# A change to a kernel

A Trainium2 kernel in raw Bass. Each change is traced through the code before it is run; then its result is given, and at the end why.

## The inputs

From the reference program:

~~~python
kernel_name = 'mk_conv_seq_d2_conv_nchw96_679cf8'
~~~

The reference program's inputs, by name, type and shape:

~~~text
x: float32 [32, 96, 56, 56]
L0_conv_conv_w: float32 [96, 1, 7, 7]
L0_conv_conv_b: float32 [96]
L0_conv_ln_g: float32 [96]
L0_conv_ln_b: float32 [96]
L0_conv_w1: float32 [96, 384]
L0_conv_b1: float32 [384]
L0_conv_w2: float32 [384, 96]
L0_conv_b2: float32 [96]
L0_conv_layer_scale: float32 [96, 1, 1]
L1_conv_conv_w: float32 [96, 1, 5, 5]
L1_conv_conv_b: float32 [96]
L1_conv_x_proj_w: float32 [14, 96]
L1_conv_dt_w: float32 [96, 6]
L1_conv_dt_b: float32 [96]
L1_conv_A_logs: float32 [96, 4]
L1_conv_Ds: float32 [96]
~~~

## The kernel

This version passes the check below. Parts that the changes do not touch are left out, as marked.

~~~python
from contextlib import ExitStack
import numpy as np
import concourse.bass as bass
from concourse import mybir
F32 = mybir.dt.float32
F32R = mybir.dt.float32r
ALU = mybir.AluOpType
ACT = mybir.ActivationFunctionType
AX_X = mybir.AxisListType.X
ds = bass.ds
IMAGES, C, H, W = 32, 96, 56, 56
L = H * W
GI = 4
GROUPS = IMAGES // GI
ROWS = 2
TOK = ROWS * W
IMG_BLK = H // ROWS
BLOCKS = GI * IMG_BLK
BLKS = 4
BT = BLKS * TOK
BANDS = L // BT
UNITS = GI * BANDS
BANK = 512
CQ = 4
QUNITS = C // CQ
TW = 4
K1, PAD1 = 7, 3
COLS1 = W + 2 * PAD1
WIN1 = ROWS * COLS1
KT1 = (ROWS + K1 - 1) // ROWS
NWIN1 = (H + 2 * PAD1) // ROWS
TURNS1 = -(-NWIN1 // TW)
SLOTS1 = 6
FF = 4 * C
FT = FF // 128
FS = 2
LN_EPS = 1e-5
CHUNK = 7
CHUNKS = BLOCKS // CHUNK
HELD = 2
K2, PAD2 = 5, 2
COLS2 = W + 2 * PAD2
WIN2 = ROWS * COLS2
KT2 = (ROWS + K2 - 1) // ROWS
NWIN2 = (H + 2 * PAD2) // ROWS
CB = 32
CBS = C // CB
TURNS2 = 2
TW2 = NWIN2 // TURNS2
SLOTS2 = 3
HALVES = 2
SLABS = 3
AHEAD = 5
ZSTEPS = 3
U_SLOTS = 3
U_AHEAD = U_SLOTS
H_SLOTS = 6
Y_LAG = 2
Z_SLOTS = 2
DA_SLOTS = 7
DA_LEAD = 5
Y_SLOTS = 2
N, R = 4, 6
EPS = 1e-9
LOG_EPS = float(np.log(np.float32(EPS)))
TILES = GI * C // 128
STEPS = TILES * N
DT0 = 2 * N * GI
ONE = DT0 + GI * R
XD = ONE + 1
assert (BANDS * STEPS) % DA_SLOTS == 0 and (BANDS * STEPS) % H_SLOTS == 0
assert TILES == CBS and GI * CB == 128
def window_copy(win, ps_stage, n):
    i, part = n // TURNS1, n % TURNS1
    a, z = part * TW, min((part + 1) * TW, NWIN1)
    return (win[:, :, i, a:z].rearrange("p c w -> p w c"),
            ps_stage[n % 2][0:WIN1, 0:(z - a) * C].rearrange("p (w c) -> p w c", c=C))
def layer0(nc, groups, x, t1, consts, x1):
    xrow = x.rearrange("b c h w -> (b c) (h w)")
    ximg = x.rearrange("b c h w -> (b c) h w")
    with ExitStack() as ctx:
        def sb(name, shape, dt=F32):
            return ctx.enter_context(nc.sbuf_tensor(name, shape, dt))
        def pb(name):
            return ctx.enter_context(nc.psum_tensor(name, [128, BANK], F32))
        def sem(name):
            return ctx.enter_context(nc.semaphore(name))
        ident = sb("ident1", [128, 128])
        w1 = sb("w1", [C, FF])
        w1_part = [sb(f"w1_{part}", [C, FF], F32R) for part in ("high", "low")]
        w2 = sb("w2", [128, FT, C])
        w2_part = [sb(f"w2_{part}", [128, FS, C], F32R) for part in ("high", "low")]
        b1 = sb("b1", [128, FT])
        b2 = sb("b2", [C, 1])
        gain = sb("gain", [C, 1])
        shift = sb("shift", [C, 1])
        scale_col = sb("scale_col", [C, 1])
        scale_row = sb("scale_row", [128, C])
        bias_row = sb("bias_row", [TOK, C])
        xpad = sb("xpad", [C, H + 2 * PAD1, COLS1])
        win = sb("win", [WIN1, C, GI, NWIN1])
        taps = [sb(f"taps1_{i}", [128, CQ, KT1, TOK]) for i in range(SLOTS1)]
        conv = sb("conv1", [TOK, BLOCKS, C])
# ... lines 104 to 167 left out
        def staged(k):
            return conv[0:C, :, :].rearrange("p b c -> p (b c)")[:, (k - 1) * L:k * L]
        BORDERS = 4
        TURNS = GI * TURNS1
        TURN = {BANDS * (i - 1) + 3 + k: i * TURNS1 + 2 * k for i in range(1, GI) for k in range(TURNS1 // 2)}
        PREPARED = 5
        last = groups - 1
        HELD_UNITS = range(UNITS - HELD, UNITS)
        @block.sync
        def _(sp):
            c = consts
            loads = [(ident[:, :], c["ident"]), (w1[:, :], c["w1"]),
                     (w2[:, :, :], c["w2"].rearrange("(t p) c -> p t c", p=128)),
                     (b1[:, :], c["b1"]),
# ... lines 182 to 187 left out
            def load_image(f, i):
                sp.dma_start(xpad[:, PAD1:PAD1 + H, PAD1:PAD1 + W],
                             ximg[ds((f * GI + i) * C, C), :, :]).then_inc(xpad_ready, 16)
            def load_taps(q):
                slot = q % SLOTS1
                sp.dma_start(taps[slot][:, :, :, :], t1[q]).then_inc(taps_ready[slot], 16)
            def load_xres(f, u):
                sp.dma_start(xres[u % 2][:, :],
                             xrow[ds((f * GI + u // BANDS) * C, C), (u % BANDS) * BT:(u % BANDS + 1) * BT]
                             ).then_inc(xres_ready[u % 2], 16)
            sp.dma_start(*loads[0]).then_inc(ident_in, 16)
            sp.wait_ge(xpad_zero, BORDERS)
            load_image(0, 0)
            for k in range(1, GI):
                sp.dma_start(staged(k), xrow[k * C:(k + 1) * C, :]).then_inc(staged_in, 16)
            load_taps(0)
            for dst, src in loads[1:]:
                sp.dma_start(dst, src).then_inc(consts_in, 16)
            for q in range(1, SLOTS1):
                load_taps(q)
            load_xres(0, 0)
            load_xres(0, 1)
            def next_image(f):
                sp.wait_ge(win_turned, f * TURNS)
                load_image(f, 0)
            def conv_taps(g, more):
                for q in range(QUNITS):
                    if more or q + SLOTS1 < QUNITS:
                        sp.wait_ge(conv_done, g * QUNITS + q + 1)
                        load_taps((q + SLOTS1) % QUNITS)
            def unit(g, u, more):
                if more and (u == 0 or u % BANDS == BANDS - 1) and (u + 1) // BANDS + 1 < GI:
                    i = (u + 1) // BANDS + 1
                    sp.wait_ge(win_turned, (g + 1) * TURNS + TURNS1 * i)
                    load_image(g + 1, i)
                sp.wait_ge(x1_done, g * UNITS + u + 1)
                sp.dma_start(x1[ds((g * GI + u // BANDS) * C, C), (u % BANDS) * BT:(u % BANDS + 1) * BT],
                             x1o[u % 2][:, :]).then_inc(x1_stored[u % 2], 16)
                if u + 2 < UNITS:
                    load_xres(g, u + 2)
                elif more:
                    load_xres(g + 1, u + 2 - UNITS)
            def group(g, after):
                for u in range(UNITS - HELD):
                    unit(g, u, True)
                if after:
                    next_image(g + 2)
                conv_taps(g + 1, after)
                for u in HELD_UNITS:
                    unit(g, u, True)
            assert last > 1
            next_image(1)
# ... lines 240 to 243 left out
            for u in range(UNITS):
                unit(last, u, False)
            for p in range(2):
                sp.wait_ge(x1_stored[p], 16 * (groups * UNITS // 2 + 1))
        @block.gpsimd
        def _(pool):
# ... lines 250 to 253 left out
            def rstd(g, c):
                pool.wait_ge(ln_var_ready, g * CHUNKS + c + 1)
                nc.gpsimd.tensor_tensor(ln_rstd[c % 2][:, :], ln_var[c % 2][:, :], minus_half[:, :],
                                        ALU.pow).then_inc(rstd_ready, 1)
            def h_low_part(g, u):
                for t in range(FS):
                    pool.wait_ge(h_high_ready, (g * UNITS + u) * FS + t + 1)
                    nc.gpsimd.tensor_tensor(h_low[u % 2][:, t, :], act_h[u % 2][:, t, :], h_high[u % 2][:, t, :],
                                            ALU.subtract).then_inc(h_low_ready[t], 1)
            def unit(g, u):
                h_low_part(g, u)
                for c, step in ln_at[u]:
                    if step == 4:
                        rstd(g, c)
            def group(g):
                for u in range(UNITS - HELD):
                    unit(g, u)
                for c, u in enumerate(HELD_UNITS):
                    unit(g, u)
                    rstd(g + 1, c)
            rstd(0, 0)
# ... lines 275 to 277 left out
            for u in range(UNITS):
                unit(last, u)
        @block.vector
        def _(dve):
# ... lines 282 to 302 left out
            def keep_windows(f, n):
                dve.wait_ge(win_turned, f * TURNS + n + 1)
                nc.vector.tensor_copy(*window_copy(win, ps_stage, n)).then_inc(win_kept_dve, 1)
            def channel_sums(g, k):
                dve.wait_ge(conv_kept, g * QUNITS + 2 * k + 2)
                nc.vector.tensor_reduce(ln_part[:, :, k], conv[:, :, 2 * k * CQ:(2 * k + 2) * CQ], AX_X,
                                        ALU.add).then_inc(ln_part_ready, 1)
            def ln(g, c, step):
# ... lines 311 to 328 left out
                elif step == 4:
                    dve.wait_ge(ln_ss_ready, n)
                    nc.vector.tensor_scalar(ln_var[k][:, :], ln_ss[k][:, :], 1.0 / C, LN_EPS, ALU.mult,
                                            ALU.add).then_inc(ln_var_ready, 1)
                else:
                    dve.wait_ge(rstd_ready, n)
                    nc.vector.tensor_tensor(blocks, blocks, ln_rstd[k][:, :].unsqueeze(2).broadcast_to(wide),
                                            ALU.mult).then_inc(ln_scaled, 1)
            def normed(g, u):
                dve.wait_ge(hn_high_ready, g * UNITS + u + 1)
                nc.vector.tensor_tensor(hn_low[u % 2][:, :], ps_back[0:C, 0:BT], hn_high[u % 2][:, :],
                                        ALU.subtract).then_inc(hn_ready, 1)
            def residual(g, u):
                dve.wait_ge(down_done, g * UNITS + u + 1)
                dve.wait_ge(xres_ready[u % 2], (g * (UNITS // 2) + u // 2 + 1) * 16)
                dve.wait_ge(x1_stored[u % 2], (g * (UNITS // 2) + u // 2 + 1) * 16)
                nc.vector.scalar_tensor_tensor(x1o[u % 2][:, :], ps_down[u % 2][0:C, 0:BT], b2[:, 0:1],
                                               xres[u % 2][:, :], ALU.add, ALU.add).then_inc(x1_done, 1)
            def keep_conv(g):
                for q in range(QUNITS):
                    dve.wait_ge(conv_done, g * QUNITS + q + 1)
                    nc.vector.tensor_tensor(
                        conv[:, :, q * CQ:(q + 1) * CQ].rearrange("p b c -> p c b"),
                        ps_stage[q % 2][0:TOK, 0:CQ * BLOCKS].rearrange("p (c b) -> p c b", c=CQ),
                        bias_row[:, q * CQ:(q + 1) * CQ].unsqueeze(2).broadcast_to([TOK, CQ, BLOCKS]),
                        ALU.add).then_inc(conv_kept, 1)
                    if q > 0 and q % 2 == 0:
                        channel_sums(g, q // 2 - 1)
                channel_sums(g, QUNITS // 2 - 1)
                dve.wait_ge(ln_part_ready, (g + 1) * (QUNITS // 2))
            def begin(g, more, held):
                a, b = HELD_UNITS
                for c, step in ((0, 0), (0, 1), (1, 0), (0, 2), (1, 1), (0, 3), (0, 4), ("windows", 0),
# ... lines 362 to 371 left out
                    elif more:
                        keep_windows(g + 1, step)
            def unit(g, u, more):
                if u + 1 < UNITS:
                    normed(g, u + 1)
# ... lines 377 to 386 left out
            def group(g, after):
                for u in range(UNITS - HELD):
                    unit(g, u, True)
                normed(g, UNITS - 1)
                residual(g, UNITS - HELD - 1)
                keep_conv(g + 1)
                begin(g + 1, after, True)
# ... lines 394 to 411 left out
        def _(act):
            def keep_windows(f, n):
                act.wait_ge(win_turned, f * TURNS + n + 1)
                nc.scalar.activation(*window_copy(win, ps_stage, n), ACT.Copy).then_inc(win_kept_act, 1)
            def square(g, c):
                act.wait_ge(ln_centred, g * CHUNKS + c + 1)
                nc.scalar.activation(sq[c % 2][:, :, :], conv[:, c * CHUNK:(c + 1) * CHUNK, :],
                                     ACT.Square).then_inc(sq_ready, 1)
            def hn_high_part(g, u):
                act.wait_ge(back_done, g * UNITS + u + 1)
                nc.scalar.activation(hn_high[u % 2][:, :], ps_back[0:C, 0:BT],
                                     ACT.Copy).then_inc(hn_high_ready, 1)
            def gelu(g, u):
                if u >= 2:
                    act.wait_ge(down_done, g * UNITS + u - 1)
                for t in range(FT):
                    act.wait_ge(up_done, (g * UNITS + u) * FT + t + 1)
                    nc.scalar.activation(act_h[u % 2][:, t, :], ps_up[t][:, 0:BT], ACT.Gelu,
                                         bias=b1[:, t:t + 1]).then_inc(gelu_done, 1)
            def h_high_part(g, u, t):
                act.wait_ge(gelu_done, (g * UNITS + u) * FT + t + 1)
                nc.scalar.activation(h_high[u % 2][:, t, :], act_h[u % 2][:, t, :], ACT.Copy).then_inc(h_high_ready, 1)
            def begin(g, more, held):
# ... lines 435 to 456 left out
                if more:
                    keep_windows(g + 1, 5)
            def unit(g, u, more):
                gelu(g, u)
                if more and u == 0:
# ... lines 462 to 471 left out
            def group(g, after):
                for u in range(UNITS - HELD):
                    unit(g, u, True)
                hn_high_part(g, UNITS - 1)
                begin(g + 1, after, True)
# ... lines 477 to 487 left out
        def _(pe):
            def turn_windows(f, first, n):
# ... lines 490 to 497 left out
                for j, w in enumerate(range(part * TW, min((part + 1) * TW, NWIN1))):
                    mm = nc.tensor.transpose(ps_stage[n % 2][0:WIN1, j * C:(j + 1) * C],
                                             pixels[:, w * WIN1:(w + 1) * WIN1], ident[0:C, 0:C])
                mm.then_inc(win_turned, 1)
            def convolve(g):
                pe.wait_ge(win_kept_dve, (g + 1) * (TURNS // 2))
                pe.wait_ge(win_kept_act, (g + 1) * (TURNS // 2))
                for q in range(QUNITS):
# ... lines 506 to 508 left out
                    for c in range(CQ):
                        for k in range(KT1):
                            mm = nc.tensor.matmul(
                                ps_stage[q % 2][0:TOK, c * BLOCKS:(c + 1) * BLOCKS],
                                taps[q % SLOTS1][0:WIN1, c, k, :],
# ... lines 514 to 516 left out
            def back(g, u):
                pe.wait_ge(ln_scaled, g * CHUNKS + (u * BLKS + BLKS - 1) // CHUNK + 1)
                if u >= 1:
                    pe.wait_ge(hn_ready, g * UNITS + u)
                for j in range(BLKS):
                    mm = nc.tensor.transpose(ps_back[0:C, j * TOK:(j + 1) * TOK],
                                             conv[:, u * BLKS + j, :], ident[0:TOK, 0:TOK])
                mm.then_inc(back_done, 1)
            def up(g, u):
                pe.wait_ge(hn_ready, g * UNITS + u + 1)
                for t in range(FT):
                    if u > 0:
                        pe.wait_ge(gelu_done, (g * UNITS + u - 1) * FT + t + 1)
                    cols = slice(t * 128, (t + 1) * 128)
                    nc.tensor.matmul(ps_up[t][:, 0:BT], w1_part[0][:, cols], hn_high[u % 2][:, :],
                                     start=True, stop=False)
                    nc.tensor.matmul(ps_up[t][:, 0:BT], w1_part[1][:, cols], hn_high[u % 2][:, :],
                                     start=False, stop=False)
                    nc.tensor.matmul(ps_up[t][:, 0:BT], w1_part[0][:, cols], hn_low[u % 2][:, :],
                                     start=False, stop=True).then_inc(up_done, 1)
            def down(g, u):
                total = ps_down[u % 2][0:C, 0:BT]
                if u >= 2:
                    pe.wait_ge(x1_done, g * UNITS + u - 1)
                for t in range(FS):
                    pe.wait_ge(h_high_ready, (g * UNITS + u) * FS + t + 1)
                    for part in range(2):
                        nc.tensor.matmul(total, w2_part[part][:, t, :], h_high[u % 2][:, t, :],
                                         start=(t == 0 and part == 0), stop=False)
                for t in range(FS, FT):
                    pe.wait_ge(gelu_done, (g * UNITS + u) * FT + t + 1)
                    nc.tensor.matmul(total, w2[:, t, :], act_h[u % 2][:, t, :], start=False, stop=False)
                for t in range(FS):
                    pe.wait_ge(h_low_ready[t], g * UNITS + u + 1)
                    mm = nc.tensor.matmul(total, w2_part[0][:, t, :], h_low[u % 2][:, t, :],
                                          start=False, stop=(t == FS - 1))
                mm.then_inc(down_done, 1)
            def begin(g, more, held):
# ... lines 555 to 569 left out
                if more:
                    for n in (4, 5):
                        turn_windows(g + 1, False, n)
            def unit(g, u, more):
                up(g, u)
                if more and u == 0:
                    for n in (6, 7):
                        turn_windows(g + 1, False, n)
                if u + 1 < UNITS:
                    back(g, u + 1)
                if more and u in TURN:
                    turn_windows(g + 1, False, TURN[u])
                    turn_windows(g + 1, False, TURN[u] + 1)
                if u > 0:
                    down(g, u - 1)
            def group(g, after):
                for u in range(UNITS - HELD):
                    unit(g, u, True)
                back(g, UNITS - 1)
                down(g, UNITS - HELD - 1)
                convolve(g + 1)
                begin(g + 1, after, True)
# ... lines 592 to 595 left out
            for t in range(FT):
                mm = nc.tensor.matmul(ps_down[0][:, t:t + 1], w1[:, t * 128:(t + 1) * 128], shift[:, 0:1],
                                      start=True, stop=True)
            mm.then_inc(shift_done, 1)
# ... lines 600 to 605 left out
            for u in range(UNITS):
                unit(last, u, False)
            down(last, UNITS - 1)
def layer1(nc, groups, x1, t2, consts, out):
    x1img = x1.rearrange("r (h w) -> r h w", h=H)
    bc = nc.dram_tensor("bc_dram", (BANDS, N, 2, GI, BT), F32, kind="Internal").ap()
    with ExitStack() as ctx:
        def sb(name, shape, dt=F32):
            return ctx.enter_context(nc.sbuf_tensor(name, shape, dt))
        def pb(name):
            return ctx.enter_context(nc.psum_tensor(name, [128, BANK], F32))
        def sem(name):
            return ctx.enter_context(nc.semaphore(name))
# ... lines 619 to 621 left out
        one_rows = sb("one_rows", [XD, 1])
        skip = sb("skip", [128, TILES, 128])
        ds_col = sb("ds_col", [128, TILES])
        conv_bias = sb("conv_bias", [128, TILES])
# ... lines 626 to 630 left out
        win = [sb(f"win2_{i}", [WIN2, CB, GI, NWIN2]) for i in range(2)]
        taps = [sb(f"taps2_{i}", [128, CQ, KT2, TOK]) for i in range(SLOTS2)]
        conv = sb("conv2", [TOK, IMG_BLK, GI * C])
        xs = sb("xs", [128, TILES, L])
        xd = sb("xd", [XD, BT])
        z_log = [sb(f"z_log{i}", [128, BT]) for i in range(Z_SLOTS)]
# ... lines 637 to 644 left out
        h_last = sb("h_last", [128, STEPS])
        y = [sb(f"y{i}", [128, BT]) for i in range(Y_SLOTS)]
        ps_front = [pb(f"ps_front{i}") for i in range(2)]
        ps_prep = [pb(f"ps_prep{i}") for i in range(2)]
        ps_q = [pb(f"ps_q{i}") for i in range(2)]
        ps_y = [pb(f"ps_y{i}") for i in range(Y_SLOTS)]
        no_q = ps_q[0][:, BT:BT + 1]
        consts_in = sem("consts2_in")
        prepared = sem("prepared2")
        slab_ready = [sem(f"slab_ready{i}") for i in range(SLABS)]
        taps_ready = [sem(f"taps2_ready{i}") for i in range(SLOTS2)]
        front_done = sem("front_done")
        front_kept = sem("front_kept")
# ... lines 658 to 678 left out
        y_added = sem("y_added")
        y_kept = sem("y_kept")
        y_stored = [sem(f"y_stored{i}") for i in range(Y_SLOTS)]
        block = ctx.enter_context(nc.Block())
        last = groups - 1
        CONSTS = 16 * 6
        BORDERS = 4
        PREPARED = 4 + TILES + 1
        S = BANDS * STEPS
        RUNS = BANDS * TILES
        KEPT = (BANDS - 1) * STEPS
        CONVS = CB // CQ
        turns = [[("turn", cb, i, p) for i in range(GI) for p in range(TURNS2)] for cb in range(CBS)]
        assert len(turns[0]) == CONVS
        units, schedule, backs = [], [[] for _ in range(S)], [[] for _ in range(S)]
        def place(step, unit):
            for piece in range(HALVES if unit[0] == "conv" else 1):
                schedule[step + piece].append((len(units), piece))
            units.append(unit)
        def place_backs(step, runs):
            for t, b in runs:
                backs[step].append(len(units))
                units.append(("back", t, b, 0))
        for k in range(CONVS):
            place(k, turns[0][k])
        for cb in range(CBS):
            for k in range(CONVS):
                if cb + 1 < CBS:
                    step = CONVS + (cb * CONVS + k) * (HALVES + 1)
                else:
                    step = CONVS + cb * CONVS * (HALVES + 1) + k * HALVES
                if step == 3 * STEPS - 1 + (STEPS - 1) % 2 - 1:
                    place_backs(step, [(0, b) for b in range(3)])
# ... lines 712 to 714 left out
                if cb + 1 < CBS:
                    place(step + HALVES, turns[cb + 1][k])
        place_backs(6 * STEPS, [(2, b) for b in range(6)] + [(0, 5), (1, 5)])
        EARLY = len(units)
        place_backs(0, [(t, BANDS - 1) for t in range(TILES)])
        FRONT = len(units)
        assert FRONT == CBS * (GI * TURNS2 + CONVS) + RUNS and max(len(pieces) for pieces in schedule) == 1
        bank = [ps_front[(i + (i >= EARLY)) % 2] for i in range(FRONT)]
        unit_step = [None] * FRONT
        for step in range(S):
            for i, piece in schedule[step]:
                if piece == 0:
                    unit_step[i] = step
        kept_at = [[] for _ in range(S)]
        for step in range(S):
            for i, piece in schedule[step]:
                if units[i][0] == "turn" or piece == HALVES - 1:
                    kept_at[step + 1].append(i)
        turn_unit = [units.index(("turn", k // GI, k % GI, TURNS2 - 1)) for k in range(CBS * GI)]
        conv_unit = [units.index(("conv", k // CONVS, k % CONVS, 0)) for k in range(QUNITS)]
        back_unit = {(t, b): units.index(("back", t, b, 0)) for t in range(TILES) for b in range(BANDS)}
        PROJECT_AT = (0, 0, 1)
        XD_AT = 2
        STORE_XD_AT = 3
        DELTA_AT = (3, 5, 7)
        Z_AT = (4, 6, 8)
        SUM_AT = (7, 9, 11)
        DXS_AT, DXS_NOW = (8, 10), 1
        LOAD_B_AT, LOAD_C_AT, LOAD_C_NOW = (6, 7, 8, 9), (10, 11), {0: 2, 1: 3}
        def z_bank(t):
            return ps_prep[(1 + t) % 2]
        def y_uses(g, r):
            k = r % Y_SLOTS
            return g * len(range(k, RUNS, Y_SLOTS)) + r // Y_SLOTS
        def next_band(g, b):
            return (g, b + 1) if b + 1 < BANDS else (g + 1, 0)
        @block.sync
        def _(sp):
            sp.dma_start(ident[:, :], consts["ident"]).then_inc(ident_in, 16)
            small = [(xproj[:, :, :], consts["xproj"]),
# ... lines 755 to 758 left out
                     (a_neg[:, :, :], consts["a_logs"])]
            def load_slab(f, first, k):
                if k >= SLABS:
                    sp.wait_ge(front_done, f * FRONT + turn_unit[k - SLABS] + 1)
                elif not first:
                    sp.wait_ge(front_done, (f - 1) * FRONT + turn_unit[k - SLABS] + 1)
                rows = slice(CB * (k % SLABS), CB * (k % SLABS) + CB)
                sp.dma_start(xpad[rows, PAD2:PAD2 + H, PAD2:PAD2 + W],
                             x1img[ds((f * GI + k % GI) * C + CB * (k // GI), CB), :, :]
                             ).then_inc(slab_ready[k % SLABS], 16)
            def load_taps(f, first, k):
                if k >= SLOTS2:
                    sp.wait_ge(front_done, f * FRONT + conv_unit[k - SLOTS2] + 1)
                elif not first:
                    sp.wait_ge(front_done, (f - 1) * FRONT + conv_unit[k - SLOTS2] + 1)
                sp.dma_start(taps[k % SLOTS2][:, :, :, :], t2[k]).then_inc(taps_ready[k % SLOTS2], 16)
            loads = [(load_slab, k, turn_unit[k] - TURNS2 + 1) for k in range(CBS * GI)]
            loads += [(load_taps, k, conv_unit[k]) for k in range(QUNITS)]
            loads.sort(key=lambda load: load[2])
            sp.wait_ge(xpad_zero, BORDERS)
            for n, (load, k, _) in enumerate(loads):
                if n == SLABS:
                    for dst, src in small:
                        sp.dma_start(dst, src).then_inc(consts_in, 16)
                load(0, True, k)
            def store(g, r):
                b, t = r // TILES, r % TILES
                sp.wait_ge(y_kept, g * RUNS + r + 2)
                sp.dma_start(out.rearrange("(i c) l -> c i l", c=C)[t * CB:(t + 1) * CB, ds(g * GI, GI),
                                                                    b * BT:(b + 1) * BT],
                             y[r % Y_SLOTS][:, :]).then_inc(y_stored[r % Y_SLOTS], 16)
            def store_xd(f, b):
                sp.wait_ge(xd_ready, f * BANDS + b + 1)
                sp.dma_start(bc[b].rearrange("n k m l -> (n k m) l"), xd[0:DT0, :]).then_inc(xd_stored, 16)
            def row(b, which, n):
                return bc[b, n, which].partition_broadcast(CB)
            def load_b(f, b, n, first=False):
                if first:
                    sp.wait_ge(xd_stored, 16)
                else:
                    sp.wait_ge(u_done, f * S + b * STEPS - N + n + 1)
                sp.dma_start(b_rows[n][:, :], row(b, 0, n)).then_inc(b_in[n], 16)
            def load_c(f, b, n, first=False):
                if not first:
                    sp.wait_ge(hc_done, f * S + b * STEPS - N + n + 1)
                sp.dma_start(c_rows[n][:, :], row(b, 1, n)).then_inc(c_in[n], 16)
            def first_slabs(f):
                for load, k, _ in loads[:SLABS]:
                    load(f, False, k)
            def group(g, ahead, first=False):
                todo = loads[SLABS:] if ahead else []
                for s in range(S):
                    b, j = s // STEPS, s % STEPS
                    f, fb = next_band(g, b)
                    if ahead == 2 and s == S - 2 * STEPS:
                        first_slabs(g + 2)
                    while todo and unit_step[todo[0][2]] <= s + AHEAD:
                        load, k, _ = todo.pop(0)
                        load(g + 1, False, k)
                    if ahead or b + 1 < BANDS:
                        if j == STORE_XD_AT:
                            store_xd(f, fb)
                        if j in LOAD_B_AT:
                            load_b(f, fb, LOAD_B_AT.index(j))
                        if j in LOAD_C_AT:
                            load_c(f, fb, LOAD_C_AT.index(j))
                    if j in LOAD_C_NOW and not (first and b == 0):
                        load_c(g, b, LOAD_C_NOW[j])
                    if s >= N + Y_LAG + 1 and (s - N - Y_LAG - 1) % N == 0:
                        store(g, (s - N - Y_LAG - 1) // N)
                store(g, RUNS - 1)
            assert last > 1
            first_slabs(1)
            store_xd(0, 0)
            for n in range(N):
                load_b(0, 0, n, True)
            for n in range(N):
                load_c(0, 0, n, True)
            group(0, 2, True)
            with sp.Fori(1, last - 1) as g:
                group(g, 2)
            group(last - 1, 1)
            group(last, 0)
            for k in range(Y_SLOTS):
                sp.wait_ge(y_stored[k], (groups * len(range(k, RUNS, Y_SLOTS)) + 1) * 16)
        @block.gpsimd
        def _(pool):
            nc.gpsimd.memset(zeros[:, :], 0.0).then_inc(prepared, 1)
            nc.gpsimd.memset(q_first[:, :], float(np.float32(1) / np.float32(EPS))).then_inc(prepared, 1)
            nc.gpsimd.memset(log_eps[:, 0:1], -LOG_EPS).then_inc(prepared, 1)
            for k in range(Y_SLOTS):
                pool.sem_inc(y_stored[k], 16)
            pool.sem_inc(y_kept, 1)
            pool.sem_inc(h_done, 1)
            pool.sem_inc(gated, 1)
            pool.sem_inc(y_added, H_SLOTS)
            pool.wait_ge(prepared, PREPARED)
            def times_x(f, b, t, first=False):
                pool.wait_ge(delta_ready, f * RUNS + b * TILES + t + 1)
                if not first:
                    pool.wait_ge(u_done, (f * BANDS + b - 1) * STEPS + (t + 1) * N)
                nc.gpsimd.tensor_tensor(dxs[:, t, :], delta[:, t, :], xs[:, t, b * BT:(b + 1) * BT],
                                        ALU.mult).then_inc(dxs_ready, 1)
            def times_b(g, s, first=False):
                b, t, n = s // STEPS, s % STEPS // N, s % N
                if t == 0:
                    pool.wait_ge(b_in[n], (g * BANDS + b + 1) * 16)
                if n == 0:
                    pool.wait_ge(dxs_ready, g * RUNS + s // N + 1)
                if not first:
                    pool.wait_ge(gated, g * S + s - U_SLOTS + 2)
                nc.gpsimd.tensor_tensor(u[s % U_SLOTS][:, :], dxs[:, t, :], b_rows[n][:, :],
                                        ALU.mult).then_inc(u_done, 1)
            def times_c(g, s):
                b, t, n = s // STEPS, s % STEPS // N, s % N
                if t == 0:
                    pool.wait_ge(c_in[n], (g * BANDS + b + 1) * 16)
                pool.wait_ge(h_done, g * S + s + 2)
                if b + 1 < BANDS:
                    nc.gpsimd.tensor_tensor(h_last[:, s % STEPS:s % STEPS + 1], h[s % H_SLOTS][:, BT - 1:BT],
                                            zeros[:, 0:1], ALU.add).then_inc(h_kept, 1)
                    pool.wait_ge(h_kept, g * KEPT + s + 1)
                nc.gpsimd.tensor_tensor(h[s % H_SLOTS][:, :], h[s % H_SLOTS][:, :], c_rows[n][:, :],
                                        ALU.mult).then_inc(hc_done, 1)
            def group(g, more, first=False):
                for s in range(S):
                    b, j = s // STEPS, s % STEPS
                    f, fb = next_band(g, b)
                    prepare = more or b + 1 < BANDS
                    if s > 0:
                        times_c(g, s - 1)
                    if prepare and j in DXS_AT:
                        times_x(f, fb, DXS_AT.index(j))
                    if j == DXS_NOW:
                        times_x(g, b, TILES - 1, b == 0 and first)
                    if prepare and j + U_AHEAD == STEPS - N:
                        pool.wait_ge(xd_stored, (f * BANDS + fb + 1) * 16)
                    if s + U_AHEAD < S:
                        times_b(g, s + U_AHEAD)
                    elif more:
                        times_b(g + 1, s + U_AHEAD - S)
                times_c(g, S - 1)
# ... lines 901 to 909 left out
        def _(dve):
# ... lines 911 to 915 left out
            for t in range(TILES):
                nc.vector.tensor_scalar(skip[:, t, :], ident[:, :], ds_col[:, t:t + 1], None,
                                        ALU.mult).then_inc(prepared, 1)
            dve.wait_ge(a_ready, 1)
            nc.vector.tensor_scalar(a_neg[:, :, :], a_neg[:, :, :], -1.0, None, ALU.mult).then_inc(prepared, 1)
            def sum_delta(f, b, t, first=False):
                n = f * RUNS + b * TILES + t + 1
                dve.wait_ge(z_step, n * ZSTEPS)
                if not first:
                    dve.wait_ge(d_a_ready, (f * BANDS + b - 1) * STEPS + (t + 1) * N)
                    dve.wait_ge(dxs_ready, n - TILES)
                nc.vector.scalar_tensor_tensor(delta[:, t, :], z_bank(t)[:, 0:BT], 0.0, z_log[t % Z_SLOTS][:, :],
                                               ALU.max, ALU.add).then_inc(delta_ready, 1)
            def scan_q(g, s):
                b, j = s // STEPS, s % STEPS
                dve.wait_ge(d_a_ready, g * S + s + 1)
                dve.wait_ge(h_done, g * S + max(s, 1))
                if s > 1:
                    dve.wait_ge(q_kept, g * KEPT + min(s - 1, KEPT))
                first = q_first[:, 0:1] if b == 0 else q_last[:, j:j + 1]
                nc.vector.tensor_tensor_scan(ps_q[s % 2][:, 0:BT], d_a[s % DA_SLOTS][:, :],
                                             no_q.broadcast_to([128, BT]), first,
                                             ALU.mult, ALU.add).then_inc(q_done, 1)
            def keep_q(g, s):
                b, j = s // STEPS, s % STEPS
                if b + 1 < BANDS:
                    dve.wait_ge(q_done, g * S + s + 1)
                    nc.vector.tensor_copy(q_last[:, j:j + 1], ps_q[s % 2][:, BT - 1:BT]).then_inc(q_kept, 1)
            def gate(g, s):
                b = s // STEPS
                dve.wait_ge(q_done, g * S + s + 1)
                if b + 1 < BANDS:
                    dve.wait_ge(q_kept, g * KEPT + s + 1)
                dve.wait_ge(u_done, g * S + s + 1)
                nc.vector.scalar_tensor_tensor(ps_q[s % 2][:, 0:BT], ps_q[s % 2][:, 0:BT], 1.0, u[s % U_SLOTS][:, :],
                                               ALU.min, ALU.mult).then_inc(gated, 1)
            def scan_h(g, s):
                b, j = s // STEPS, s % STEPS
                dve.wait_ge(gated, g * S + s + 2)
                dve.wait_ge(y_added, g * S + s + 1)
                first = zeros[:, 0:1]
                if b > 0:
                    dve.wait_ge(h_kept, g * KEPT + s - STEPS + 1)
                    first = h_last[:, j:j + 1]
                nc.vector.tensor_tensor_scan(h[s % H_SLOTS][:, :], d_a[s % DA_SLOTS][:, :], ps_q[s % 2][:, 0:BT], first,
                                             ALU.mult, ALU.add).then_inc(h_done, 1)
            def group(g, more):
                scan_q(g, 0)
                for s in range(S):
                    b, j = s // STEPS, s % STEPS
                    f, fb = next_band(g, b)
                    keep_q(g, s)
                    gate(g, s)
                    if (more or b + 1 < BANDS) and j in SUM_AT:
                        sum_delta(f, fb, SUM_AT.index(j))
                    if s + 1 < S:
                        scan_q(g, s + 1)
                    scan_h(g, s)
# ... lines 974 to 980 left out
        def _(act):
            def keep_front(f, i):
                kind, cb, k, p = units[i]
                act.wait_ge(front_done, f * FRONT + i + 1)
                if kind == "turn":
                    src = bank[i][0:WIN2, 0:TW2 * CB].rearrange("p (w c) -> p w c", c=CB)
                    dst = win[cb % 2][:, :, k, p * TW2:(p + 1) * TW2].rearrange("p c w -> p w c")
                else:
                    src = bank[i][0:TOK, 0:CQ * BLOCKS].rearrange("p (c i b) -> p c i b", c=CQ, i=GI)
                    dst = conv[:, :, cb * 128:(cb + 1) * 128].rearrange("p b (c i) -> p c i b",
                                                                        i=GI)[:, k * CQ:(k + 1) * CQ, :, :]
                nc.scalar.activation(dst, src, ACT.Copy).then_inc(front_kept, 1)
            def silus(f, burst):
                act.preload_act_table_set("silu_and_others")
                for i in burst:
                    _, t, b, _ = units[i]
                    act.wait_ge(front_done, f * FRONT + i + 1)
                    nc.scalar.activation(xs[:, t, b * BT:(b + 1) * BT], bank[i][:, 0:BT], ACT.Silu,
                                         bias=conv_bias[:, t:t + 1]).then_inc(front_kept, 1)
                act.preload_act_table_set("natural_log_exp_and_others")
            def keep_xd(f, b, first=False):
                act.wait_ge(xd_done, f * BANDS + b + 1)
                if not first:
                    act.wait_ge(z_done, (f * BANDS + b) * TILES)
                    act.wait_ge(xd_stored, (f * BANDS + b) * 16)
                nc.scalar.activation(xd[:, :], ps_prep[0][0:XD, 0:BT], ACT.Identity,
                                     bias=one_rows[:, 0:1]).then_inc(xd_ready, 1)
            def softplus(f, b, t, late, first=False):
                n = (f * RUNS + b * TILES + t) * ZSTEPS
                z = z_log[t % Z_SLOTS][:, :]
                if late:
                    act.wait_ge(z_step, n + 2)
                    nc.scalar.activation(z, z, ACT.Ln, bias=1.0).then_inc(z_step, 1)
                    return
                act.wait_ge(z_done, f * RUNS + b * TILES + t + 1)
                if t >= Z_SLOTS:
                    act.wait_ge(delta_ready, f * RUNS + b * TILES + t - Z_SLOTS + 1)
                elif not first:
                    act.wait_ge(delta_ready, f * RUNS + b * TILES)
                nc.scalar.activation(z, z_bank(t)[:, 0:BT], ACT.Abs).then_inc(z_step, 1)
                act.wait_ge(z_step, n + 1)
                nc.scalar.activation(z, z, ACT.Exp, scale=-1.0).then_inc(z_step, 1)
            def clip_a(g, s, first=False):
                b, t, n = s % S // STEPS, s % STEPS // N, s % N
                if n == 0:
                    act.wait_ge(delta_ready, g * RUNS + s // N + 1)
                if not first:
                    act.wait_ge(h_done, g * S + s - DA_SLOTS + 2)
                nc.scalar.activation(d_a[s % DA_SLOTS][:, :], delta[:, t, :], ACT.Relu, bias=log_eps[:, 0:1],
                                     scale=a_neg[:, t, n:n + 1]).then_inc(clipped, 1)
            def exp_a(g, s):
                act.wait_ge(clipped, g * S + s + 1)
                nc.scalar.activation(d_a[s % DA_SLOTS][:, :], d_a[s % DA_SLOTS][:, :], ACT.Exp,
                                     bias=LOG_EPS).then_inc(d_a_ready, 1)
            def keep_y(g, r):
                act.wait_ge(y_added, g * S + (r + 1) * N + H_SLOTS)
                act.wait_ge(y_stored[r % Y_SLOTS], (y_uses(g, r) + 1) * 16)
                nc.scalar.activation(y[r % Y_SLOTS][:, :], ps_y[r % Y_SLOTS][:, 0:BT], ACT.Copy).then_inc(y_kept, 1)
            def group(g, more):
                for s in range(S):
                    b, j = s // STEPS, s % STEPS
                    f, fb = next_band(g, b)
                    ahead = s + DA_LEAD
                    if more or ahead < S:
                        clip_a(g, ahead)
                    if more:
                        for i in kept_at[s]:
                            keep_front(g + 1, i)
                    if s >= N + Y_LAG and (s - N - Y_LAG) % N == 0:
                        keep_y(g, (s - N - Y_LAG) // N)
                    if more or ahead < S:
                        exp_a(g, ahead)
                    if more or b + 1 < BANDS:
                        if j == XD_AT:
                            keep_xd(f, fb)
                        if j - 1 in Z_AT:
                            softplus(f, fb, Z_AT.index(j - 1), True)
                        if j in Z_AT:
                            softplus(f, fb, Z_AT.index(j), False)
                    if s == 0:
                        silus(g, backs[0])
                    elif more and backs[s]:
                        silus(g + 1, backs[s])
                keep_y(g, RUNS - 1)
            act.preload_act_table_set("natural_log_exp_and_others")
            act.wait_ge(consts_in, CONSTS)
# ... lines 1067 to 1084 left out
            group(last, False)
        @block.tensor
        def _(pe):
            def front_waits(f, i, first=False):
                kind, cb, k, p = units[i]
                need = i if i == EARLY else i - 1
                if kind == "turn":
                    slab = cb * GI + k
                    pe.wait_ge(slab_ready[slab % SLABS], (f * (CBS * GI // SLABS) + slab // SLABS + 1) * 16)
                elif kind == "conv":
                    n = cb * CONVS + k
                    pe.wait_ge(taps_ready[n % SLOTS2], (f * (QUNITS // SLOTS2) + n // SLOTS2 + 1) * 16)
                    need = max(need, units.index(("turn", cb, GI - 1, TURNS2 - 1)) + 1)
                else:
                    need = max(need, units.index(("conv", cb, CONVS - 1, 0)) + 1)
                if need > 0 or not first:
                    pe.wait_ge(front_kept, f * FRONT + need)
            def front(i, piece):
                kind, cb, k, p = units[i]
                if kind == "turn":
                    slab = cb * GI + k
                    rows = slice(CB * (slab % SLABS), CB * (slab % SLABS) + CB)
                    pixels = xpad[rows, :, :].rearrange("p r w -> p (r w)")
                    for w in range(TW2):
                        mm = nc.tensor.transpose(bank[i][0:WIN2, w * CB:(w + 1) * CB],
                                                 pixels[:, (p * TW2 + w) * WIN2:(p * TW2 + w + 1) * WIN2],
                                                 ident[rows, rows])
                else:
                    n = cb * (CB // CQ) + k
                    for c in range(piece * CQ // HALVES, (piece + 1) * CQ // HALVES):
                        for w in range(KT2):
                            mm = nc.tensor.matmul(
                                bank[i][0:TOK, c * BLOCKS:(c + 1) * BLOCKS],
                                taps[n % SLOTS2][0:WIN2, c, w, :],
                                win[cb % 2][:, k * CQ + c, :, w:w + IMG_BLK],
                                start=(w == 0), stop=(w == KT2 - 1))
                if kind == "turn" or piece == HALVES - 1:
                    mm.then_inc(front_done, 1)
            def back(f, i):
                _, t, b, _ = units[i]
                front_waits(f, i)
                for j in range(BLKS):
                    mm = nc.tensor.transpose(bank[i][:, j * TOK:(j + 1) * TOK],
                                             conv[:, b * BLKS + j, t * 128:(t + 1) * 128], ident[0:TOK, 0:TOK])
                mm.then_inc(front_done, 1)
            def project(f, b, t, first=False):
                pe.wait_ge(front_kept, f * FRONT + back_unit[t, b] + 1)
                if t == 0 and not first:
                    pe.wait_ge(delta_ready, f * RUNS + (b - 1) * TILES + 2)
                mm = nc.tensor.matmul(ps_prep[0][0:XD, 0:BT], xproj[:, t, :], xs[:, t, b * BT:(b + 1) * BT],
                                      start=(t == 0), stop=(t == TILES - 1))
                if t == TILES - 1:
                    mm.then_inc(xd_done, 1)
            def delta_rows(f, b, t, first=False):
                if t == 0:
                    pe.wait_ge(xd_ready, f * BANDS + b + 1)
                    if not first:
                        pe.wait_ge(delta_ready, f * RUNS + b * TILES)
                if t == 2:
                    pe.wait_ge(delta_ready, f * RUNS + b * TILES + 1)
                z = z_bank(t)
                nc.tensor.matmul(z[:, 0:BT], dtw[:, t, :], xd[:, :],
                                 start=True, stop=True).then_inc(z_done, 1)
            def add_y(g, s):
                b, t, n = s // STEPS, s % STEPS // N, s % N
                r = b * TILES + t
                total = ps_y[r % Y_SLOTS][:, 0:BT]
                if n == 0:
                    pe.wait_ge(y_kept, g * RUNS + max(r - Y_SLOTS + 1, 0) + 1)
                    nc.tensor.matmul(total, skip[:, t, :], xs[:, t, b * BT:(b + 1) * BT],
                                     start=True, stop=False)
                pe.wait_ge(hc_done, g * S + s + 1)
                nc.tensor.matmul(total, ident[:, :], h[s % H_SLOTS][:, :],
                                 start=False, stop=(n == N - 1)).then_inc(y_added, 1)
            def group(g, more):
                for s in range(S):
                    b, j = s // STEPS, s % STEPS
                    f, fb = next_band(g, b)
                    starts = [i for i, piece in schedule[s] if piece == 0] if more else []
                    burst = backs[s] if more or s == 0 else []
                    if not burst:
                        for i in starts:
                            front_waits(g + 1, i)
                    if s >= Y_LAG:
                        add_y(g, s - Y_LAG)
                    if burst:
                        for i in burst:
                            back(g if s == 0 else g + 1, i)
                        for i in starts:
                            front_waits(g + 1, i)
                    pieces = schedule[s] if more else []
                    if s >= Y_LAG:
                        for i, piece in pieces:
                            front(i, piece)
                    if more or b + 1 < BANDS:
                        for t in range(TILES):
                            if j == PROJECT_AT[t]:
                                project(f, fb, t)
                        if j in DELTA_AT:
                            delta_rows(f, fb, DELTA_AT.index(j))
                    if s < Y_LAG:
                        for i, piece in pieces:
                            front(i, piece)
                for s in range(S - Y_LAG, S):
                    add_y(g, s)
            pe.wait_ge(ident_in, 16)
            for i in range(EARLY):
                if units[i][0] == "back":
                    back(0, i)
                else:
                    front_waits(0, i, True)
                    for piece in range(HALVES if units[i][0] == "conv" else 1):
                        front(i, piece)
            pe.wait_ge(prepared, PREPARED)
            for t in range(TILES):
                project(0, 0, t, True)
            for t in range(TILES):
                delta_rows(0, 0, t, True)
            if last:
                with pe.Fori(0, last) as g:
                    group(g, True)
            group(last, False)
def banded(w, k):
    cols = W + k - 1
    kt = (ROWS + k - 1) // ROWS
    t = np.zeros((C, kt * ROWS, cols, ROWS, W), np.float32)
    for o in range(ROWS):
        for j in range(W):
            t[:, o:o + k, j:j + k, o, j] = w
    t = t.reshape(QUNITS, CQ, kt, ROWS * cols, TOK).transpose(0, 3, 1, 2, 4)
    return np.pad(t, ((0, 0), (0, 128 - ROWS * cols), (0, 0), (0, 0), (0, 0)))
def lay_out(i):
    channel, image = np.divmod(np.arange(128), GI)
    def rows(a):
        a = a.reshape((TILES, CB) + a.shape[1:]).swapaxes(0, 1)
        return np.ascontiguousarray(np.repeat(a, GI, axis=0))
    xproj = np.zeros((128, TILES, XD), np.float32)
    dtw = np.zeros((XD, TILES, 128), np.float32)
# ... lines 1223 to 1225 left out
    for t in range(TILES):
        for p in range(128):
# ... lines 1228 to 1234 left out
            dtw[ONE, t, p] = i["L1_conv_dt_b"][c]
    return {
        "x": i["x"], "t1": banded(i["L0_conv_conv_w"][:, 0], K1), "ident": np.eye(128, dtype=np.float32),
        "w1": i["L0_conv_w1"], "w2": i["L0_conv_w2"], "b1": np.ascontiguousarray(i["L0_conv_b1"].reshape(FT, 128).T), "b2": i["L0_conv_b2"],
# ... lines 1239 to 1245 left out
def program(nc, groups, a, out):
    x1 = nc.dram_tensor("x1_dram", (IMAGES * C, L), F32, kind="Internal").ap()
    layer0(nc, groups, a["x"], a["t1"], a, x1)
    layer1(nc, groups, x1, a["t2"], a, out)
def kernel(**inputs):
    import concourse.bacc as bacc
    from concourse.bass_utils import run_bass_kernel_spmd
    nc = bacc.Bacc("TRN2", target_bir_lowering=False, num_devices=1)
    arrays = {name: np.ascontiguousarray(a) for name, a in lay_out({k: np.asarray(v) for k, v in inputs.items()}).items()}
    a = {name: nc.dram_tensor(f"in_{name}_dram", v.shape, mybir.dt.from_np(v.dtype), kind="ExternalInput").ap()
         for name, v in arrays.items()}
    out = nc.dram_tensor("out_dram", (IMAGES * C, L), F32, kind="ExternalOutput").ap()
    program(nc, GROUPS, a, out)
    r = run_bass_kernel_spmd(nc, [{f"in_{name}_dram": v for name, v in arrays.items()}], core_ids=[0])
    return r.results[0]["out_dram"].reshape(IMAGES, C, H, W)
~~~

## The check

Each version is built for the chip and then run in the instruction-level simulator with its race detector on. The run must end, and the outputs must be finite and agree with the reference within bounds. A version can fail by a data race, a semaphore race, a deadlock, NaN or inf, wrong values, a read of memory that it has not written, or a refusal by the build. The simulator fills memory that was never written with NaN and refuses most reads of bytes that still belong to an earlier tile. The race detector takes semaphore waits and drains, with what follows from them, as order. Queue order serves between TensorE's matmuls and transposes, except in the row-tile case below; on another engine it does not order a compute instruction's write after an earlier compute instruction's read, whatever the distance. It also counts as data races, when nothing orders them, two engines on one PSUM bank and 32-partition quadrant, reads included; two matmuls from different row tiles of one tiling mode into one bank and quadrant; and two Pool instructions in which different Q7 cores both read or both write the same 16 partitions, the cores being counted from each operand's start partition. A wait on an engine's compute instruction covers its earlier compute instructions. Most reads of SBUF or PSUM bytes last written under another tensor's name are refused, padding included.

## Change 1, to the kernel above

~~~diff
--- before.py
+++ after.py
@@ -55,7 +55,7 @@
 U_SLOTS = 3
 U_AHEAD = U_SLOTS
 H_SLOTS = 6
-Y_LAG = 2
+Y_LAG = 3
 Z_SLOTS = 2
 DA_SLOTS = 7
 DA_LEAD = 5
@@ -805,16 +805,18 @@
             def first_slabs(f):
                 for load, k, _ in loads[:SLABS]:
                     load(f, False, k)
+            def begin_at(load, k, unit):
+                last_use = {load_slab: turn_unit, load_taps: conv_unit}[load]
+                slots, pieces = {load_slab: (SLABS, 1), load_taps: (SLOTS2, HALVES)}[load]
+                free = unit_step[last_use[k - slots]] + pieces + 1 if k >= slots else 0
+                return max(unit_step[unit] - AHEAD, free)
             def group(g, ahead, first=False):
-                todo = loads[SLABS:] if ahead else []
+                todo = sorted(loads[SLABS:], key=lambda load: begin_at(*load)) if ahead else []
                 for s in range(S):
                     b, j = s // STEPS, s % STEPS
                     f, fb = next_band(g, b)
                     if ahead == 2 and s == S - 2 * STEPS:
                         first_slabs(g + 2)
-                    while todo and unit_step[todo[0][2]] <= s + AHEAD:
-                        load, k, _ = todo.pop(0)
-                        load(g + 1, False, k)
                     if ahead or b + 1 < BANDS:
                         if j == STORE_XD_AT:
                             store_xd(f, fb)
@@ -826,7 +828,11 @@
                         load_c(g, b, LOAD_C_NOW[j])
                     if s >= N + Y_LAG + 1 and (s - N - Y_LAG - 1) % N == 0:
                         store(g, (s - N - Y_LAG - 1) // N)
-                store(g, RUNS - 1)
+                    while todo and begin_at(*todo[0]) <= s:
+                        load, k, _ = todo.pop(0)
+                        load(g + 1, False, k)
+                for r in range(RUNS - 2, RUNS):
+                    store(g, r)
             assert last > 1
             first_slabs(1)
             store_xd(0, 0)
@@ -1145,14 +1151,14 @@
                 z = z_bank(t)
                 nc.tensor.matmul(z[:, 0:BT], dtw[:, t, :], xd[:, :],
                                  start=True, stop=True).then_inc(z_done, 1)
+            def skip_y(g, r):
+                b, t = r // TILES, r % TILES
+                pe.wait_ge(y_kept, g * RUNS + max(r - Y_SLOTS + 1, 0) + 1)
+                nc.tensor.matmul(ps_y[r % Y_SLOTS][:, 0:BT], skip[:, t, :], xs[:, t, b * BT:(b + 1) * BT],
+                                 start=True, stop=False)
             def add_y(g, s):
-                b, t, n = s // STEPS, s % STEPS // N, s % N
-                r = b * TILES + t
-                total = ps_y[r % Y_SLOTS][:, 0:BT]
-                if n == 0:
-                    pe.wait_ge(y_kept, g * RUNS + max(r - Y_SLOTS + 1, 0) + 1)
-                    nc.tensor.matmul(total, skip[:, t, :], xs[:, t, b * BT:(b + 1) * BT],
-                                     start=True, stop=False)
+                n = s % N
+                total = ps_y[s // N % Y_SLOTS][:, 0:BT]
                 pe.wait_ge(hc_done, g * S + s + 1)
                 nc.tensor.matmul(total, ident[:, :], h[s % H_SLOTS][:, :],
                                  start=False, stop=(n == N - 1)).then_inc(y_added, 1)
@@ -1167,6 +1173,8 @@
                             front_waits(g + 1, i)
                     if s >= Y_LAG:
                         add_y(g, s - Y_LAG)
+                    if s % N == Y_LAG - 1:
+                        skip_y(g, s // N)
                     if burst:
                         for i in burst:
                             back(g if s == 0 else g + 1, i)
~~~

### Trace

1. Hunks in order.
   - Hunk 1: `Y_LAG` 2 to 3. It shifts `add_y`, `keep_y`, `store` and the `s < Y_LAG` placement of front pieces.
   - Hunk 2: SP gains `begin_at`; `todo` is re-sorted by it and the load loop leaves the head of the step (`xpad`, `taps`, `slab_ready`, `taps_ready`, `front_done`).
   - Hunk 3: that loop lands after `store`; the tail now stores runs `RUNS - 2` and `RUNS - 1` (`y`, `y_kept`, `y_stored`).
   - Hunk 4: the skip matmul moves from `add_y` into `skip_y` (`ps_y`, `xs`, `skip`, `y_kept`).
   - Hunk 5: PE calls `skip_y(g, s // N)` when `s % N == Y_LAG - 1`, before the burst.

2. Constants: BT=448, BANDS=7, STEPS=12, S=84, RUNS=21, FRONT units per group, `CONVS`=8, `HALVES`=2, `H_SLOTS`=6.

3. Are all runs stored exactly once? `store` fires at s≥8 with (s-8)%4==0: s=8 gives 0, s=80 gives 18, and s=84 is absent. The tail covers 19 and 20. `keep_y` fires at s=7 (run 0), 11 (run 1), up to 83 (run 19), and the tail keeps run 20. Both lists are 0..20.

4. Is each run's accumulation in order? `skip_y(r)` is issued at step 4r+2, after `add_y(4r-1)`, the last of run r-1 in the other bank. `add_y(4r)` follows at step 4r+3. Run 0: skip at s=2, add of 0 at s=3. Run 10: skip at 42, add of 40 at 43. Run 20: skip at 82, add of 80 at 83, then the tail adds 81, 82, 83. `start=True` comes first each time and `stop` at n=3, within one PE queue, whose matmuls the Trainium skill's TensorE page says start and complete in program order.

5. Can `skip_y` overwrite an unread bank? It waits `y_kept, g * RUNS + max(r - Y_SLOTS + 1, 0) + 1`. With the initial 1, run r≥1 needs g·21+r, met once `keep_y(r-2)` completes. Run 0 of group g needs g·21+1, so run 20 of the previous group, in the same bank 0, has been kept. Run 1 shares bank 1 with run 19, covered by the same value. No PE/ACT bank conflict.

6. Who wrote `xs` before `skip_y`? With the old lag of 2 the skip matmul was issued at s=4r+2 too, so its place is unchanged. `project` for that band waits `front_kept ... back_unit[t, b] + 1` earlier in the queue. Overwrites by `silus` wait on `front_done` of later PE backs: tile 0 bands 0..2 at step 35 (run 6 skipped at 26), tile 2 band 5 at step 72 (run 17 skipped at 70). Skip stays ahead of the burst in any step. One placement of backs is left out (lines 712-714), but relative order is unchanged there.

7. PE now waits for older products: at step s it knows `hc_done` of s-3, not s-2. Does an overwrite lose protection it took from that? ACT's `silus` overwrite `xs`, which Pool reads in `times_x`. At step 35 PE has add 32, hence Pool up to its step 33; band 2 tiles were multiplied at Pool steps 20, 22, 25. At step 72 PE has add 69, Pool step 70; band 5 was read at 56, 58 and 61. Band 6, at the next group's step 0, follows the tail add of 83. `ps_prep` rests on explicit waits: `project` on `delta_ready` +2, `delta_rows` on `xd_ready` and `delta_ready`. Nothing is uncovered.

8. Reuse of `h`: `scan_h(g, s)` waits `y_added` g·84+s+1; with initial 6 that means `add_y(s-6)` done, now issued at PE step s-3. PE there needs `hc_done` of s-6 only. No cycle. The next group's first scan needs add 78, issued at step 81. `keep_y(r)` waits g·84+4(r+1)+6, exactly the add of step 4r+3, issued at PE step 4r+6, one before ACT's 4r+7.

9. `y` slots: `keep_y(20)` waits store 18, issued at SP step 80; `keep_y(19)` waits store 17 at step 76. Store 20 cannot be in flight together with store 18 on `y_stored[0]`, because the keep between them waited. At group 1, `keep_y(0)` needs store 20 of group 0, which the SP tail issues. The count is unchanged.

10. `begin_at` as Python: keys are functions, and `turn_unit`, `conv_unit` cover k-slots≥0. `unit_step` of turns and convs is never None, since `place` enters them in `schedule`; only the step-0 EARLY backs and other backs are None and are not looked up. The sort is legal.

11. Load times. Slab 3: use at step 6, slab 0 last used at step 1, free=3, so begin 3. Slab 4: use 10, free 5, begin 5. Slab 11: use 52, begin 47. Taps 0: use 8, begin 3. Convs 8..15 of the middle: use minus 5. Conv 17: use 58, conv 14 starts at 50, free 53. Conv 19: use 62, free 59. Conv 23: use 70, conv 20 starts at 64, free 67. Every begin is at least 3 steps before its use and at most 67, so `todo` empties.

12. Can SP block before a needed load? At step s a `store` waits on ACT step s-1, which needs PE step s-2 at most; units there use loads with begin ≤ s-5, already issued. `store_xd` at j=3 waits ACT j=2, itself PE j=1. `load_b` waits Pool step s-1, whose DVE inputs hang on ACT's `d_a` five steps older and, for the load at j=9, on ACT's `softplus` at j=5. The load waits reach `front_done` one full step behind (conv 20's second half at 65 for the load at 67). No cycle.

13. Per-slot order and semaphores: slab k waits `front_done` of slab k-3, whose PE use waited `slab_ready`; likewise taps. Begins rise within each slot, so the re-sort does not swap two loads of one slot. `first_slabs(g + 2)` at s=60 waits on turns 9..11 of group g+1, the last at step 55, and slab 11 was requested at 47. No two in-flight DMAs share a semaphore, which the Trainium skill's DMA page advises.

14. Bursts: at step 35 ACT's `keep_y(7)` needs add 31 from PE step 34, and it precedes `silus`. PE's `skip_y` waits for a keep three steps older, ahead of any burst. Front pieces at s=2 merely move behind an empty project/delta slot. The last group has `todo=[]` and no fronts; its tails balance.

15. Weighing: no race, lost wait or count error was found. The riskiest new access is `skip_y` opening `ps_y[r % 2]` apart from its adds, closed by its `y_kept` wait and by step 4r+2 preceding step 4r+3. The second is the delayed loads, closed by the three-step margin. The forecast is a pass.

Verdict before the run: it passes the check (chance of passing: 93 in 100).

### Result

The version passed the check. It also gave the right result on a Trainium2 chip.

## Why change 1 passed

A near version deadlocked:

~~~text
DeadlockException: Deadlock detected!
simulate(): machine quiescent with 6 timeline(s) still parked — deadlock:
  Core 0: ACT waits for SP, SP waits for ACT.
  The program has branches, so an instruction said to be still to come may never run.
  Core 0: ACT is stuck at I-16721 (Activation, kernel.py:1043): y_stored1 (Sem185) is 160 and must be >= 176. SP I-10123 (DMACopy, kernel.py:787) would add 16, but comes 1 instruction after I-21409, where SP is stuck; 26 more instructions would add to it.
[cut]
~~~

From that version to this one:

~~~diff
--- before.py
+++ after.py
@@ -832,5 +832,6 @@
                         load, k, _ = todo.pop(0)
                         load(g + 1, False, k)
-                store(g, RUNS - 1)
+                for r in range(RUNS - 2, RUNS):
+                    store(g, r)
             assert last > 1
             first_slabs(1)
~~~

With `Y_LAG = 3`, the loop in `group` stores run r at step 4r+8. Step 80 stores run 18, and run 19 would need step 84, while S is 84. The tail `for r in range(RUNS - 2, RUNS):` therefore stores runs 19 and 20, so every run is stored once.

The near version kept `store(g, RUNS - 1)`, so run 19 was never stored. Odd runs use `y_stored[1]`, and the code expects ten per group. `y_stored1` starts at 16 and gains nine stores of group 0, giving 160. `keep_y(1, 1)` waits for `(y_uses(g, r) + 1) * 16`, which is 11·16 = 176, exactly the message.

SP is then likely at the `y_kept` wait of `store(1, 1)`. It needs 24, but `y_kept` is 1+21+1 = 23, because ACT cannot finish `keep_y(1, 1)`. The message puts the next `DMACopy` that would add to `y_stored1` one instruction after SP's stop, as in `store`, where the copy follows the wait. At the old lag of 2, the loop itself stored run 19 at step 83, so one tail store was enough.

The rule is the code's own count, and the message confirms it.

The trace in hindsight. The forecast was right. Step 3 decided it, with step 9 for the slot counts. Step 11, "Slab 4: use 10, free 5, begin 5": the load's key is `turn_unit[k] - TURNS2 + 1`, the unit just before the second turn. For slab 4 that is the conv of step 11, so begin is 6. Step 11, "Slab 11: use 52, begin 47", and step 13, "requested at 47": the conv of step 53 gives 48. The margin of three steps survives. The conv placement rests on left-out lines. Step 13, "No two in-flight DMAs share a semaphore": the six `small` loads share `consts_in`, waited at the full `CONSTS`. Step 6 rested partly on left-out placements. The simulator pass settles the doubts about order and cycles there; the chip run shows right values.

To carry over. When a change delays a pipelined loop's stores by a step, recount which iterations the loop still reaches and match the tail to the rest, then compare increments per slot and group with what the next group's wait expects.
